# A change to a kernel

A Trainium2 kernel in raw Bass. Each change is traced through the code before it is run; then its result is given, and at the end why.

## The inputs

The reference program's inputs, by name, type and shape:

~~~text
x: float32 [8, 256, 512]
ctx_2048: float32 [8, 256, 512]
L0_attn_qkv_w: float32 [1536, 512]
L0_attn_qkv_b: float32 [1536]
L0_attn_gate_w: float32 [512, 512]
L0_attn_gate_b: float32 [512]
L0_attn_proj_w: float32 [512, 512]
L0_attn_proj_b: float32 [512]
L0_attn_norm_w: float32 [512]
L0_xattn_Wq: float32 [1024, 512]
L0_xattn_Wk: float32 [512, 128]
L0_xattn_Wv: float32 [512, 128]
L0_xattn_Wsk: float32 [512, 128]
L0_xattn_Wsv: float32 [512, 128]
L0_xattn_Wo: float32 [512, 512]
L0_ffn_base_w: float32 [512, 512]
L0_ffn_base_b: float32 [512]
L0_ffn_router_w: float32 [8, 512]
L0_ffn_router_b: float32 [8]
L0_ffn_lora_A: float32 [8, 512, 16]
L0_ffn_lora_B: float32 [8, 16, 512]
~~~

## The kernel

This version passes the check below. Parts that the changes do not touch are left out, as marked.

~~~python
from contextlib import ExitStack
import numpy as np
import concourse.bass as bass
from concourse import mybir
F32 = mybir.dt.float32
BF16 = mybir.dt.bfloat16
ALU = mybir.AluOpType
ACT = mybir.ActivationFunctionType
AX = mybir.AxisListType
P = 128
S = 32
NB, N, C = 8, 256, 512
T = N // P
KT = C // P
HA, DA = 16, 32
HT = P // DA
# ... lines 17 to 19 left out
G = HB // KVB
WIN = 64
QB = N // S
KB = N // (2 * S)
E, R = 8, 16
# ... lines 25 to 98 left out
def program(nc, d, out):
    (f_at, f_arr), (b_at, b_arr) = constants()
    ctx = ExitStack()
    with ctx:
        def sb(name, shape, dt=F32):
            return ctx.enter_context(nc.sbuf_tensor(name, shape, dt))
        class Signal:
# ... lines 106 to 112 left out
            def before(self, eng, b):
                if not (isinstance(b, int) and b == 0):
                    eng.wait_ge(self.sem, self.per * b)
# ... lines 116 to 132 left out
        eye, ones, ramp, neghalf, halfm = fc("eye"), fc("ones"), fc("ramp"), fc("neghalf"), fc("halfm")
        eyeb, rep = bc("eye"), bc("rep")
# ... lines 135 to 142 left out
        qkv_sign = sb("qkv_sign", [P, KT, 3 * C], BF16)
        proj_sign = sb("proj_sign", [P, KT, C], BF16)
        base_t = sb("base_t", [P, KT, C])
# ... lines 146 to 148 left out
        rl = sb("rl", [P, KT, E + P])
        lora_b = sb("lora_b", [P, C])
        qkv_bias = sb("qkv_bias", [P, 3 * C])
# ... lines 152 to 158 left out
        x_res = sb("x_res", [P, T, C])
        xq = sb("xq", [P, T, C], BF16)
        xq_t = sb("xq_t", [P, KT, N], BF16)
        st_a = sb("st_a", [P, 8, T])
        nat = sb("nat", [P, T, 3, C])
# ... lines 164 to 176 left out
        out_a = sb("out_a", [P, T, C])
# ... lines 178 to 198 left out
        x2 = sb("x2", [P, T, C])
        router_nat = x2[0:E, 0, :]
        x2_t = sb("x2_t", [P, KT, N])
        g_c = sb("g_c", [P, 12, T, E])
        gs_c = sb("gs_c", [P, 6, T])
        gm = sb("gm", [P, T, P])
        gm_t = sb("gm_t", [P, T, P])
        mv_c = sb("mv_c", [P, T, 2])
        rs_c = sb("rs_c", [P, 3, T])
        z_c = x2
        ps = ctx.enter_context(nc.psum_tensor("ps", [P, 8, 512], F32))
        bank = lambda k: ps[:, k, :]
        bankb = lambda k: ps[:, k, :].bitcast(BF16)
# ... lines 212 to 238 left out
        nat_here = Signal("nat_here", 6)
# ... lines 240 to 255 left out
        outa_here = Signal("outa_here", 2)
# ... lines 257 to 263 left out
        oq_here = Signal("oq_here", 1)
        pr_full = Signal("pr_full", 2)
        za_here = Signal("za_here", 2)
# ... lines 267 to 269 left out
        x1_here = Signal("x1_here", 2)
# ... lines 271 to 274 left out
        ct_here = Signal("ct_here", 2)
# ... lines 276 to 299 left out
        x2t_here = Signal("x2t_here", 2)
# ... lines 301 to 303 left out
        gm_here = Signal("gm_here", 1)
        gm_turn = Signal("gm_turn", 1)
        gmt_here = Signal("gmt_here", 1)
        x2_kept = Signal("x2_kept", 1)
        ff_full = Signal("ff_full", 2)
        zc_here = Signal("zc_here", 2)
# ... lines 310 to 326 left out
        NEXT, A, B, C_ = -1, 0, 1, 2
        def run(eng, stages, late=None, mix=None):
            def step(i):
                if late and isinstance(i, int) and i == 0:
                    late()
                if mix and isinstance(i, int) and i == 1:
                    mix()
                for lag, stage in stages:
                    if not isinstance(i, int) or 0 <= i - lag < NB:
                        stage(i - lag)
            for i in range(-1, 2):
                step(i)
            with eng.Fori(2, NB - 1) as i:
                step(i)
            for i in range(NB - 1, NB + 2):
                step(i)
        @block.sync
        def _(sp):
# ... lines 345 to 390 left out
            def a0(b):
# ... lines 392 to 398 left out
            def c2(b):
                y_here(sp, b)
                sp.dma_start(one(ov, b), z_c[:, :, :]).then_inc(y_sent.sem, 16)
# ... lines 402 to 405 left out
        def _(pool):
# ... lines 407 to 413 left out
            def a0(b):
# ... lines 415 to 428 left out
            def a1(b):
                za_here.before(pool, b)
                for t in range(T):
                    ins = pool.tensor_tensor(x_res[:, t, :], x_in[:, t, :], proj_bias[:, :], ALU.add)
                ins.then_inc(x_kept.sem, 1)
            def a3(b):
# ... lines 435 to 439 left out
                for t in range(T):
                    ins = pool.tensor_scalar(y_a[:, t, :], out_a[:, t, :], st_a[:, 5, t:t + 1], 127.0, ALU.mult, ALU.mult)
# ... lines 442 to 445 left out
                for t in range(T):
                    ins = pool.tensor_scalar(xq[:, t, :], y_a[:, t, :], MAGIC, MAGIC, ALU.add, ALU.subtract)
                ins.then_inc(o_round.sem, 1)
            def a4(b):
                va_here(pool, b)
                pool.tensor_tensor(rs_a[:, 3, :], rs_a[:, 2, :], neghalf, ALU.pow).then_inc(ra_here.sem, 1)
            def b4(b):
                vb_here(pool, b)
                pool.tensor_tensor(rs_b[:, 1, :], rs_b[:, 0, :], neghalf, ALU.pow).then_inc(rb_here.sem, 1)
            def c1(b):
                x2_turn(pool, b)
                for t in range(T):
                    ins = pool.tensor_tensor(z_c[:, t, :], x2[:, t, :], base_bias[:, :], ALU.add)
                ins.then_inc(x2_kept.sem, 1)
# ... lines 460 to 466 stand in the diff
            act.dma_start(cb[:, P:], d["const_b"][:, P:CB]).then_inc(const_in.sem, 16)
            for n in range(4):
                act.wait_ge(raw_in[n % 2].sem, 16 * (n // 2 + 1))
                if n >= 2:
                    act.wait_ge(turned.sem, n - 1)
                act.activation(sgn[n % 2], raw[n % 2], ACT.Sign).then_inc(signed.sem, 1)
            for n in range(3):
                act.wait_ge(turned.sem, n + 1)
                act.activation(qkv_sign[:, :, n * C:(n + 1) * C].rearrange("p k (j o) -> p k j o", j=4),
                               ps[:, 2 * n:2 * n + 2, :].bitcast(BF16).rearrange("p b (k j o) -> p (b k) j o", k=2, j=4),
                               ACT.Copy).then_inc(kept.sem, 1)
            act.wait_ge(turned.sem, 4)
            act.activation(proj_sign[:, :, :].rearrange("p k (j o) -> p k j o", j=4),
                           ps[:, 6:8, :].bitcast(BF16).rearrange("p b (k j o) -> p (b k) j o", k=2, j=4),
                           ACT.Copy).then_inc(kept.sem, 1)
            def late():
                act.wait_ge(turned.sem, 5)
                act.activation(rl[:, :, 0:E], ps[:, 4, 0:KT * E].rearrange("p (k e) -> p k e", e=E), ACT.Copy).then_inc(kept.sem, 1)
                act.wait_ge(turned.sem, 6)
                act.activation(base_t[:, :, :], ps[:, 4:8, :], ACT.Copy).then_inc(kept.sem, 1)
            def mix():
                act.wait_ge(mix_in.sem, 48)
                for f in range(2):
                    act.activation(wkv[:, 0:2, :, :].rearrange("p s k (r f d) -> p (s k) r f d", r=4, f=2)[:, :, :, f, :],
                                   wk_raw.rearrange("p k (f r d) -> p k f r d", f=2, r=4)[:, :, f, :, :], ACT.Copy)
# ... lines 492 to 496 left out
            def a1(b):
                xq_turn(act, b)
                pr_full.before(act, b)
                act.activation(xq_t[:, :, :].rearrange("p k (t n) -> p t k n", t=T),
                               bankb(0).rearrange("p (t k n) -> p t k n", t=T, k=KT), ACT.Copy).then_inc(xq_here.sem, 1)
            def a1_state(b):
                kv_full(act, b)
                for s in range(HT):
                    ins = act.activation(kv_bd[s * S:(s + 1) * S, :, s * S:(s + 1) * S],
                                          bank(0)[s * S:(s + 1) * S, :].rearrange("p (k n) -> p k n", k=KT)[:, :, s * S:(s + 1) * S], ACT.Copy)
                ins.then_inc(kv_here.sem, 1)
            def a1_q(b):
                qt_turn(act, b)
                act.activation(q_t[:, :, :], bank(1).rearrange("p (k n) -> p k n", k=KT), ACT.Copy).then_inc(qt_here.sem, 1)
            def a1_v(b):
                vt_turn(act, b)
                for t in range(T):
                    act.activation(v8t[t].rearrange("p (c a) d -> p a c d", a=HT),
                                   ps[:, 0:4, t * P:(t + 1) * P].rearrange("p a (c d) -> p a c d", c=4), ACT.Copy).then_inc(vt_here.sem, 1)
            def a2_m(b, t):
                m_turn(act, b, t + 1)
                act.activation(maxt_a[:, :], bankb(3)[:, 0:P], ACT.Copy).then_inc(m_here.sem, 1)
            def a2_x(b, t, strips):
                for a in strips:
# ... lines 521 to 523 left out
                    act.activation(p_a[:, a * HT:(a + 1) * HT, :], bank(a).rearrange("p (h n) -> p h n", h=HT),
                                   ACT.Exp, scale=DA ** -0.5).then_inc(pa_here.sem, 1)
            def a3_sq(b, t):
                outa_here(act, b, t + 1)
                act.activation(nat[:, t, 0, :], out_a[:, t, :], ACT.Square,
                               accum_out=st_a[:, 3, t:t + 1]).then_inc(sq_here.sem, 1)
# ... lines 530 to 536 stand in the diff
                    sa_here(act, b)
                    x2_here.before(act, b)
                    norm_apply(out_a, rs_a, 2, x1, t).then_inc(x1_here.sem, 1)
            def b4_x2(b, t):
                    sh_here(act, b)
                    y_sent.before(act, b)
                    norm_apply(x1, rs_b, 0, x2, t).then_inc(x2_here.sem, 1)
            def c2_y(b):
                sc_here(act, b)
                for t in range(T):
                    ins = norm_apply(z_c, rs_c, 0, z_c, t)
                ins.then_inc(y_here.sem, 1)
            def b1_x1(b, t):
                    x1_turn(act, b, t + 1)
                    act.activation(x1_t[:, :, t * P:(t + 1) * P], bank(6 + t).rearrange("p (k n) -> p k n", k=KT),
                                   ACT.Copy).then_inc(x1t_here.sem, 1)
            def b1_c(b, t):
                    c_turn(act, b, t + 1)
                    act.activation(c_t[:, :, t * P:(t + 1) * P], bank(6 + t).rearrange("p (k n) -> p k n", k=KT),
                                   ACT.Copy).then_inc(ct_here.sem, 1)
            def b1_k(b):
                k_full(act, b)
                for half in range(2):
                    act.activation(k_b[:, half, :, :, :].rearrange("p c s k -> p s c k"),
                                   bank(6).rearrange("p (s c k) -> p s c k", s=2, c=QB), ACT.Copy,
                                   scale=halfm[:, half:half + 1]).then_inc(k_here.sem, 1)
            def b1_v(b):
                v_full(act, b)
                act.activation(v_b[:, :, :, 0:DB], bank(7).rearrange("p (j g d) -> p j g d", j=KB, g=KVB), ACT.Copy).then_inc(v_here.sem, 1)
            def b1_q(b, n):
                q_full(act, b, n + 1)
                act.activation(q_b[:, :, 2 * n:2 * n + 2, :].rearrange("p i h q -> p h i q"),
                               bank(4 + n).rearrange("p (h i q) -> p h i q", h=2, i=QB),
                               ACT.Copy).then_inc(q_here.sem, 1)
            def b2(b, half):
                mb_turn(act, b, half + 1)
                act.activation(maxt_b[:, half, :, :], bankb(4).rearrange("p (i n) -> p i n", i=QB), ACT.Copy).then_inc(mb_here.sem, 1)
            def b3(b, m):
# ... lines 575 to 577 left out
                cols = 4 * P if j < KB - 1 else 2 * P
                for s in range(4):
                    stb_full(act, b, 4 * m + s + 1)
                    act.activation(p_b[:, j % 2, s, 0:cols], bank(4 + s)[:, 0:cols], ACT.Exp,
# ... lines 582 to 602 stand in the diff
            pe.wait_ge(eye_in.sem, 16)
            for n in range(4):
                pe.wait_ge(signed.sem, n + 1)
                for k in range(KT):
                    for j in range(4):
                        mm = pe.transpose(bankb(2 * n + k // 2)[:, (k % 2) * C + j * P:(k % 2) * C + (j + 1) * P],
                                          sgn[n % 2][:, j, k * P:(k + 1) * P], eyeb)
# ... lines 610 to 618 left out
            def late():
                pe.wait_ge(rout_in.sem, 16)
                for k in range(KT):
                    mm = pe.transpose(bank(4)[:, k * E:(k + 1) * E], router_nat[0:E, k * P:(k + 1) * P], eye[0:E, 0:E])
# ... lines 623 to 625 left out
                for k in range(KT):
                    for j in range(4):
                        mm = pe.transpose(bank(4 + k)[:, j * P:(j + 1) * P], raw[0][:, j, k * P:(k + 1) * P], eye)
                mm.then_inc(turned.sem, 1)
                pe.wait_ge(kept.sem, 6)
                pe.wait_ge(late_in.sem, LATE_IN)
            def mix():
# ... lines 633 to 640 stand in the diff
                mm.then_inc(xq_turn.sem, 1)
            def a1_qkv(b, t, which=range(3)):
                for w in which:
# ... lines 644 to 665 stand in the diff
                mm.then_inc(kv_full.sem, 1)
            def a1_v(b, t):
                if t == 0:
                    qt_here(pe, b)
                    kv_here(pe, b)
                    if not (isinstance(b, int) and b < 2):
# ... lines 672 to 674 left out
                for j in range(GRP):
                    c, a = j // HT, j % HT
                    mm = pe.transpose(bank(a)[:, (t * 4 + c) * DA:(t * 4 + c + 1) * DA],
                                      v8[a * S:(a + 1) * S, c * TOK:(c + 1) * TOK, :].rearrange("p n h -> p (n h)"),
                                      eye[a * S:(a + 1) * S, a * S:(a + 1) * S])
                mm.then_inc(vt_turn.sem, 1)
            def a2_s(b, t, quarters):
                    t8_here(pe, b)
                    if 0 in quarters:
                        if t == 0:
                            vt_here(pe, b)
                        else:
                            outa_here(pe, b, 1)
                        for a in range(HT):
# ... lines 689 to 698 left out
            def a2_m(b, t):
                    m_parts(pe, b, t + 1)
                    carried(pe, "pe")
                    pe.transpose(bankb(3)[:, 0:P], maxp_a[:, :, :].rearrange("p a s -> p (a s)"), eyeb).then_inc(m_turn.sem, 1)
            def a2_x(b, t, quarters):
                    if 0 in quarters:
                        m_here(pe, b, t + 1)
                    for c in quarters:
                        toks = slice(c * TOK, (c + 1) * TOK)
                        for a in range(HT):
                            rows = slice(a * S, (a + 1) * S)
                            pe.matmul(bank(a)[:, c * P:(c + 1) * P], sel[rows, c, :], maxt_a[rows, :], start=(c == 0), stop=False)
                        for a in range(HT):
                            rows = slice(a * S, (a + 1) * S)
                            mm = pe.matmul(bank(a)[:, c * P:(c + 1) * P], k8[rows, t, toks, :].rearrange("p n h -> p (n h)"),
                                           q8[rows, t, toks, :].rearrange("p n h -> p (n h)"), start=False, stop=(c == HT - 1))
                            if c == HT - 1:
                                mm.then_inc(st_full.sem, 1)
            def a2_v(b, t):
                    pa_here(pe, b, 4 * t + 4)
                    for c in range(4):
                        for a in range(HT):
                            pe.matmul(bank(0)[a * S:(a + 1) * S, c * P:(c + 1) * P], v8t[t][:, c * HT + a, :],
                                      p_a[:, a * HT + c, :], start=True, stop=True)
                        for a in range(HT):
                            mm = pe.matmul(bank(1)[a * S:(a + 1) * S, c * P:(c + 1) * P], ones[:, 0:S], p_a[:, a * HT + c, :],
                                           start=True, stop=True)
                    mm.then_inc(oa_full.sem, 1)
            def a2_rec(b):
                        for f in range(KT):
                            mm = pe.matmul(bank(2)[:, f * P:(f + 1) * P], q_t[:, f, :], kv_bd[:, f, :], start=True, stop=True)
                        mm.then_inc(rec_full.sem, 1)
# ... lines 731 to 752 stand in the diff
                        mm = pe.transpose(bank(6 + t)[:, k * P:(k + 1) * P], x1[:, t, k * P:(k + 1) * P], eye)
                    mm.then_inc(x1_turn.sem, 1)
            def b1_c(b):
                c_here(pe, b)
                pb_here.before(pe, b)
                for t in range(T):
                    for k in range(KT):
                        mm = pe.transpose(bank(6 + t)[:, k * P:(k + 1) * P], c_in[:, t, k * P:(k + 1) * P], eye)
                    mm.then_inc(c_turn.sem, 1)
            def b1_q(b, n, ks):
                if 0 in ks:
                    ct_here(pe, b)
                    zb_here.before(pe, b)
# ... lines 766 to 773 left out
            def b1_k(b, src):
                    if src == 0:
                        ct_here(pe, b)
# ... lines 777 to 792 left out
            def b2(b, half, pair):
# ... lines 794 to 823 left out
            def b2_max(b, half):
# ... lines 825 to 828 left out
            def b3_s(b, m):
                half, j = m // KB, m % KB
# ... lines 831 to 839 left out
                for r in range(4):
                    at = slice(r * S, r * S + 10)
                    pe.matmul(bank(4 + r)[:, 0:nb * P], side[at, j, :],
                              maxt_b[at, half, 2 * j:2 * j + nb, :].rearrange("p i (h q) -> p h i q", h=G), start=False, stop=False)
# ... lines 844 to 850 left out
            def b3_w(b, m):
                half, j = m // KB, m % KB
                pb_here(pe, b, 4 * m + 4)
                if m == 0 and not (isinstance(b, int) and b + 1 >= NB):
                    outa_here(pe, b + 1)
# ... lines 856 to 858 left out
                for n in range(2):
                    for r in range(4):
                        o = bank(2 + n)[strip[r], :].rearrange("p (h q) -> p h q", h=2)[:, :, 2 * S * j:2 * S * j + nq]
                        mm = pe.matmul(o, v_b[:, j, 4 * half + r, :], p_b[:, j % 2, r, 2 * n * nq:2 * (n + 1) * nq].rearrange("p (h q) -> p h q", h=2),
                                       start=(j == 0), stop=True, skip_group_check=True)
                mm.then_inc(pv_done.sem, 1)
            def b4(b, t, n):
                of_here(pe, b, n + 1)
                for k in (2 * n, 2 * n + 1):
# ... lines 868 to 922 stand in the diff
        def _(dve):
            for n in range(4):
                dve.wait_ge(raw_in[n % 2].sem, 16 * (n // 2 + 1))
                dve.tensor_reduce(abs_sums[:, n:n + 1], raw[n % 2], AX.XY, ALU.add, apply_absolute_value=True).then_inc(summed.sem, 1)
# ... lines 927 to 932 left out
            link0(dve.tensor_reduce(wscale[:, 2:3], bank(3)[:, 0:3], AX.X, ALU.add))
            link0(dve.tensor_copy(wscale[:, 3:4], bank(3)[:, 3:4]))
            link0(dve.tensor_scalar(wscale[:, 0:1], wscale[:, 2:3], 1.0 / (3 * C * C), 1e-5, ALU.mult, ALU.max))
            link0(dve.tensor_scalar(wscale[:, 1:2], wscale[:, 3:4], 1.0 / (C * C), 1e-5, ALU.mult, ALU.max))
            link0(dve.tensor_scalar(wscale[:, 0:2], wscale[:, 0:2], 1.0 / 127.0, None, ALU.mult))
# ... lines 938 to 940 left out
            def a0(b):
                c = ch["a1"]; c.start(dve, b)
                x_here(dve, b)
                dve.tensor_reduce(st_a[:, 7, :], x_in[:, :, :], AX.X, ALU.max, apply_absolute_value=True).then_inc(tmpa.sem, 1)
                tmpa(dve, b)
                c.link(dve.tensor_scalar(st_a[:, 0, :], st_a[:, 7, :], 1e-5, None, ALU.max))
                dve.reciprocal(st_a[:, 1, :], st_a[:, 0, :]).then_inc(a_max.sem, 1)
                c.link(dve.tensor_scalar(st_a[:, 2, :], st_a[:, 0, :], wscale[:, 0:1], None, ALU.mult))
                c.end()
# ... lines 950 to 956 stand in the diff
                    dst = (q8[:, t, :, :], k8[:, t, :, :], v8[:, :, :])[w]
                    nat_here(dve, b, 3 * t + w + 1)
                    if t and w == 2:
                        vt_turn(dve, b, 1)
                    dve.transpose(dst.rearrange("p n h -> p h n"), nat[:, t, w, :].rearrange("p (h d) -> p h d", d=DA)).then_inc(t8_here.sem, 1)
            def a2_max(b, t):
# ... lines 963 to 965 left out
                    for n in range(2):
                        s_full(dve, b, 2 * t + n + 1)
                        dve.tensor_reduce(max_a[:, 0, 2 * n:2 * n + 2, :],
                                          ps[:, 2 * n:2 * n + 2, :].rearrange("p a (c n) -> p a c n", c=HT),
                                          AX.X, ALU.max).then_inc(s_max.sem, 1)
                    s_max(dve, b, 2 * t + 2)
                    c.link(dve.tensor_scalar(piece[0], max_a[:, 0, :, :], -1.0, None, ALU.mult))
                    c.link(dve.scalar_tensor_tensor(max_a[:, 1, :, :], max_a[:, 0, :, :], -1.0, piece[0], ALU.mult, ALU.subtract))
                    c.link(dve.tensor_copy(piece[1], max_a[:, 1, :, :]))
                    dve.tensor_tensor(piece[2], max_a[:, 1, :, :], piece[1], ALU.subtract).then_inc(m_parts.sem, 1)
                    if t:
                        c.end()
            def a2_out(b, t):
# ... lines 979 to 984 stand in the diff
                    c.link(dve.transpose(out_a[:, t, :].rearrange("p (h d) -> p h d", d=DA), back(0)))
                    c.link(dve.reciprocal(rinv_a[:, :], sum_a[:, :, 0]))
                    ins = dve.tensor_tensor(out_a[:, t, :].rearrange("p (h d) -> p h d", d=DA),
                                            out_a[:, t, :].rearrange("p (h d) -> p h d", d=DA),
                                            rinv_a[:, :].unsqueeze(2).to_broadcast([P, HA, DA]), ALU.mult)
                    if t == 0:
                        ins.then_inc(outa_here.sem, 1)
# ... lines 992 to 994 left out
            def a2_rec(b):
                    out1(dve, b)
                    rec_full(dve, b)
                    dve.tensor_tensor(out_a[:, 1, :], bank(2), out_a[:, 1, :], ALU.add).then_inc(outa_here.sem, 1)
            def a3_ms(b):
                sq_here(dve, b)
                dve.tensor_scalar(rs_a[:, 0, :], st_a[:, 3, :], 1.0 / C, EPS_RMS, ALU.mult, ALU.add).then_inc(ms_here.sem, 1)
            def a3(b):
                c = ch["a3"]; c.start(dve, b)
                rms_here(dve, b)
                for t in range(T):
                    ins = dve.scalar_tensor_tensor(out_a[:, t, :], out_a[:, t, :], rs_a[:, 1, t:t + 1], norm_w[:, :], ALU.mult, ALU.mult)
                c.link(ins)
                c.link(dve.tensor_reduce(st_a[:, 7, :], out_a[:, :, :], AX.X, ALU.max, apply_absolute_value=True))
                c.link(dve.tensor_scalar(st_a[:, 4, :], st_a[:, 7, :], 1e-5, None, ALU.max))
                dve.reciprocal(st_a[:, 5, :], st_a[:, 4, :]).then_inc(b_max.sem, 1)
                c.link(dve.tensor_scalar(st_a[:, 6, :], st_a[:, 4, :], wscale[:, 1:2], None, ALU.mult))
                c.end()
# ... lines 1013 to 1019 stand in the diff
                carried(dve, "dve")
                for t in range(T):
                    ins = dve.bn_aggr(mv[:, t, :], stats[:, t, :])
                c.link(ins)
                dve.tensor_scalar(rs[:, row, :], mv[:, :, 1], EPS_LN, None, ALU.add).then_inc(here.sem, 1)
            def norm_shift(b, mv, rs, row, rstd, done):
                rstd(dve, b)
                dve.scalar_tensor_tensor(rs[:, row + 2, :], mv[:, :, 0], -1.0, rs[:, row + 1, :], ALU.mult, ALU.mult).then_inc(done.sem, 1)
            def a4_stats(b):
                c = ch["a4"]; c.start(dve, b)
                za_here(dve, b)
                norm_stats(c, out_a, mv_a, rs_a, 2, va_here)
                c.end()
            def a4(b):
                norm_shift(b, mv_a, rs_a, 2, ra_here, sa_here)
            def b2(b, half, pair, n):
                    sb_full(dve, b, 8 * half + 2 * pair + n + 1)
                    for i in ((2 * pair, 2 * pair + 1) if pair == 0 else (2 * pair,)):
                        k = 1 if pair == 0 else 2
                        cols = 2 * S * (min(i, 2) + 1)
                        ins = dve.tensor_reduce(max_b[:, half, 0, i:i + k, 2 * n:2 * n + 2],
# ... lines 1041 to 1043 left out
            def b2_max(b, half):
                c = ch["b2"]
                if half == 0:
# ... lines 1047 to 1056 left out
            half = G * QB // 2
            def b3(b, r):
# ... lines 1059 to 1064 left out
            def b3_on(b, r):
                c = ch["b3"]
# ... lines 1067 to 1070 left out
                dve.tensor_tensor(on_b[:, :, r * DB:(r + 1) * DB], o_nat[:, :, 0:DB],
                                  rinv_b[:, :].unsqueeze(2).to_broadcast([P, G * QB, DB]), ALU.mult).then_inc(on_here.sem, 1)
                if r:
                    c.end()
            def b3_of(b, n):
                        on_here(dve, b)
                        dve.transpose(o_fb[:, 2 * n:2 * n + 2, :].rearrange("p h (i q) -> p (h i) q", q=S),
                                      on_b[:, n * half:(n + 1) * half, :]).then_inc(of_here.sem, 1)
            def b4_z(b, t):
                wo_full(dve, b, t + 1)
                dve.tensor_tensor(x1[:, t, :], bank(4 + t), x1[:, t, :], ALU.add).then_inc(zb_here.sem, 1)
            def b4(b):
                c = ch["b4"]; c.start(dve, b)
# ... lines 1084 to 1086 left out
            def b4_x2(b):
                norm_shift(b, mv_b, rs_b, 0, rb_here, sh_here)
            def c1(b):
                c = ch["c1"]; c.start(dve, b)
# ... lines 1091 to 1097 stand in the diff
            def c1_top(b):
                c = ch["c1"]
# ... lines 1100 to 1106 stand in the diff
                    c.link(dve.tensor_reduce(gs_c[:, 1 + n, :], gr(at), AX.X, ALU.max))
                    c.link(dve.tensor_tensor(gr(3), gr(at), wide(1 + n), ALU.is_equal))
                    c.link(dve.tensor_tensor(gr(4), gr(3), rmp, ALU.mult))
                    c.link(dve.tensor_reduce(gs_c[:, 3, :], gr(4), AX.X, ALU.max))
                    c.link(dve.tensor_tensor(gr(6 + n), gr(4), wide(3), ALU.is_equal))
                    if n == 0:
                        c.link(dve.scalar_tensor_tensor(gr(5), gr(6), -2.0, gr(2), ALU.mult, ALU.add))
                        at = 5
                c.link(dve.tensor_tensor(gr(8), gr(6), gr(7), ALU.add))
                c.link(dve.tensor_tensor(gr(9), gr(8), gr(2), ALU.mult))
                ins = dve.tensor_reduce(gs_c[:, 4, :], gr(9), AX.X, ALU.add)
                ins.then_inc(g1.sem, 1); g1(dve, b, 1)
                dve.reciprocal(gs_c[:, 5, :], gs_c[:, 4, :]).then_inc(g1.sem, 1); g1(dve, b, 2)
                dve.scalar_tensor_tensor(gr(10), gr(9), SCALING, wide(5), ALU.mult, ALU.mult).then_inc(g1.sem, 1); g1(dve, b, 3)
                gm_turn.before(dve, b)
                for t in range(T):
                    ins = dve.tensor_tensor(gm[:, t, :].rearrange("p (e r) -> p e r", e=E), pl[:, t, E:E + P].rearrange("p (e r) -> p e r", e=E),
                                            g_c[:, 10, t, :].unsqueeze(2).to_broadcast([P, E, R]), ALU.mult)
                ins.then_inc(gm_here.sem, 1)
                c.end()
# ... lines 1127 to 1133 stand in the diff
                norm_stats(c, z_c, mv_c, rs_c, 0, vc_here)
                c.end()
            def c2_y(b):
# ... lines 1137 to 1152 stand in the diff
def kernel(**inputs):
    import ml_dtypes
    import concourse.bacc as bacc
    from concourse.bass_utils import run_bass_kernel_spmd
# ... lines 1157 to 1163 left out
    out = nc.dram_tensor("y", (NB, N, C), F32, kind="ExternalOutput").ap()
# ... lines 1165 to 1167 left out
~~~

## The check

Each version is built for the chip and then run in the instruction-level simulator with its race detector on. The run must end, and the outputs must be finite and agree with the reference within bounds. A version can fail by a data race, a semaphore race, a deadlock, NaN or inf, wrong values, a read of memory that it has not written, or a refusal by the build. The simulator fills memory that was never written with NaN and refuses most reads of bytes that still belong to an earlier tile. The race detector takes semaphore waits and drains, with what follows from them, as order. Queue order serves between TensorE's matmuls and transposes, except in the row-tile case below; on another engine it does not order a compute instruction's write after an earlier compute instruction's read, whatever the distance. It also counts as data races, when nothing orders them, two engines on one PSUM bank and 32-partition quadrant, reads included; two matmuls from different row tiles of one tiling mode into one bank and quadrant; and two Pool instructions in which different Q7 cores both read or both write the same 16 partitions, the cores being counted from each operand's start partition. A wait on an engine's compute instruction covers its earlier compute instructions. Most reads of SBUF or PSUM bytes last written under another tensor's name are refused, padding included.

## Change 1, to the kernel above

~~~diff
--- before.py
+++ after.py
@@ -460,7 +460,7 @@
             def c2(b):
                 vc_here(pool, b)
                 pool.tensor_tensor(rs_c[:, 1, :], rs_c[:, 0, :], neghalf, ALU.pow).then_inc(rc_here.sem, 1)
-            run(pool, [(A, a1), (C_, c1), (A, a3), (C_, c2), (NEXT, a0), (A, a4), (B, b4)])
+            run(pool, [(A, a3), (NEXT, a0), (A, a1), (C_, c1), (A, a4), (C_, c2), (B, b4)])
         @block.scalar
         def _(act):
             act.dma_start(cb[:, 0:P], d["const_b"][:, 0:P]).then_inc(eye_in.sem, 16)
@@ -530,7 +530,7 @@
             def a3_t(b):
                 oq_turn(act, b)
                 act.activation(xq_t[:, :, :].rearrange("p k (t n) -> p t k n", t=T),
-                               bankb(1).rearrange("p (t k n) -> p t k n", t=T, k=KT), ACT.Copy).then_inc(oq_here.sem, 1)
+                               bankb(0).rearrange("p (t k n) -> p t k n", t=T, k=KT), ACT.Copy).then_inc(oq_here.sem, 1)
             def norm_apply(z, rs, row, dst, t):
                 return act.activation(dst[:, t, :], z[:, t, :], ACT.Identity, scale=rs[:, row + 1, t:t + 1], bias=rs[:, row + 2, t:t + 1])
             def a4(b, t):
@@ -582,21 +582,21 @@
                                    scale=DB ** -0.5).then_inc(pb_here.sem, 1)
             def c1_x2(b, t):
                     x2_turn(act, b, t + 1)
-                    act.activation(x2_t[:, :, t * P:(t + 1) * P], bank(6 + t).rearrange("p (k n) -> p k n", k=KT),
+                    act.activation(x2_t[:, :, t * P:(t + 1) * P], bank(1).rearrange("p (k n) -> p k n", k=KT),
                                    ACT.Copy).then_inc(x2t_here.sem, 1)
             def c1(b):
                 lg_here(act, b)
                 act.activation(g_c[:, 2, :, :], g_c[:, 1, :, :], ACT.Exp).then_inc(ex_here.sem, 1)
             def c2(b):
                 gm_turn(act, b)
-                act.activation(gm_t[:, :, :], bank(0)[:, 0:2 * P].rearrange("p (t n) -> p t n", t=T), ACT.Copy).then_inc(gmt_here.sem, 1)
+                act.activation(gm_t[:, :, :], bank(1)[:, 0:2 * P].rearrange("p (t n) -> p t n", t=T), ACT.Copy).then_inc(gmt_here.sem, 1)
             of = lambda f, n: lambda b: f(b, n)
             of = lambda f, *n: lambda b: f(b, *n)
-            run(act, [(C_, of(c1_x2, 0)), (C_, of(c1_x2, 1)), (B, of(b1_x1, 0)), (B, of(b1_x1, 1)), (C_, c1), (A, a1_q), (A, a1_state), (A, a1_v),
+            run(act, [(B, of(b1_x1, 0)), (B, of(b1_x1, 1)), (A, a1_q), (A, a1_state), (A, a1_v),
                       (A, of(a2_m, 0)), (B, b1_k), (A, of(a2_x, 0, range(HT))), (B, of(b1_q, 0)), (B, b1_v), (A, of(a3_sq, 0)),
-                      (A, of(a2_m, 1)), (A, of(a2_x, 1, range(HT))), (B, of(b1_q, 1)), (A, of(a3_sq, 1)),
-                      (B, of(b2, 0)), (C_, c2), (A, a3_t), (B, of(b2, 1)),
-                      (B, of(b3, 0)), (B, of(b3, 1)), (NEXT, a1), (B, of(b3, 2)), (B, of(b3, 3)), (B, of(b3, 4)), (B, of(b3, 5)),
+                      (A, of(a2_m, 1)), (A, of(a2_x, 1, range(HT))), (B, of(b1_q, 1)), (A, of(a3_sq, 1)), (C_, of(c1_x2, 0)), (C_, of(c1_x2, 1)),
+                      (B, of(b2, 0)), (C_, c1), (A, a3_t), (C_, c2), (B, of(b2, 1)),
+                      (B, of(b3, 0)), (NEXT, a1), (B, of(b3, 1)), (B, of(b3, 2)), (B, of(b3, 3)), (B, of(b3, 4)), (B, of(b3, 5)),
                       (B, of(b3, 6)), (B, of(b3, 7)), (A, of(b1_c, 0)), (A, of(b1_c, 1)), (C_, c2_y), (B, of(b4_x2, 0)), (B, of(b4_x2, 1)), (A, of(a4, 0)), (A, of(a4, 1))], late, mix)
         @block.tensor
         def _(pe):
@@ -633,8 +633,7 @@
                 pe.wait_ge(mixed.sem, 1)
             def a1(b):
                 x_round(pe, b)
-                if not (isinstance(b, int) and b == 0):
-                    za_here(pe, b - 1, 1)
+                za_here.before(pe, b)
                 for t in range(T):
                     for k in range(KT):
                         mm = pe.transpose(bankb(0)[:, t * C + k * P:t * C + (k + 1) * P], xq[:, t, k * P:(k + 1) * P], eyeb)
@@ -644,22 +643,21 @@
                     n = 3 * t + w
                     if n == 0:
                         xq_here(pe, b)
-                        za_here.before(pe, b)
-                    if n >= 2:
-                        nat_here(pe, b, n - 1)
+                    else:
+                        nat_here(pe, b, n)
                     for k in range(KT):
-                        mm = pe.matmul(bank(1 - n % 2), xq_t[:, k, t * P:(t + 1) * P], qkv_sign[:, k, w * C:(w + 1) * C],
+                        mm = pe.matmul(bank(0), xq_t[:, k, t * P:(t + 1) * P], qkv_sign[:, k, w * C:(w + 1) * C],
                                        start=(k == 0), stop=(k == KT - 1))
                     mm.then_inc(qkv_full.sem, 1)
             def a1_qt(b):
                 nat_here(pe, b)
+                if not (isinstance(b, int) and b < 3):
+                    zc_here(pe, b - 3)
                 for k in range(KT):
                     mm = pe.transpose(bank(1)[:, k * P:(k + 1) * P], nat[:, 1, 0, k * P:(k + 1) * P], eye)
                 mm.then_inc(qt_turn.sem, 1)
             def a1_state(b):
                 nat_here(pe, b)
-                if not (isinstance(b, int) and b < 2):
-                    gm_here(pe, b - 2)
                 for k in range(KT):
                     mm = pe.matmul(bank(0)[:, k * P:(k + 1) * P], nat[:, 0, 1, k * P:(k + 1) * P], nat[:, 0, 2, k * P:(k + 1) * P],
                                    start=True, stop=True)
@@ -731,22 +729,20 @@
             def a3_t(b):
                 o_round(pe, b)
                 outa_here(pe, b)
-                if not (isinstance(b, int) and b < 2):
-                    zc_here(pe, b - 2, 1)
                 for t in range(T):
                     for k in range(KT):
-                        mm = pe.transpose(bankb(1)[:, t * C + k * P:t * C + (k + 1) * P], xq[:, t, k * P:(k + 1) * P], eyeb)
+                        mm = pe.transpose(bankb(0)[:, t * C + k * P:t * C + (k + 1) * P], xq[:, t, k * P:(k + 1) * P], eyeb)
                 mm.then_inc(oq_turn.sem, 1)
             def a3(b, t):
                 if t == 0:
-                    if not (isinstance(b, int) and b < 2):
-                        zc_here(pe, b - 2)
                     oq_here(pe, b)
+                else:
+                    za_here(pe, b, 1)
                 for k in range(KT):
-                    mm = pe.matmul(bank(t), xq_t[:, k, t * P:(t + 1) * P], proj_sign[:, k, :], start=(k == 0), stop=(k == KT - 1))
+                    mm = pe.matmul(bank(0), xq_t[:, k, t * P:(t + 1) * P], proj_sign[:, k, :], start=(k == 0), stop=(k == KT - 1))
                 mm.then_inc(pr_full.sem, 1)
             def b1_x1(b):
-                x2t_here.before(pe, b)
+                ct_here(pe, b)
                 for t in range(T):
                     x1_here(pe, b, t + 1)
                     for k in range(KT):
@@ -868,55 +864,49 @@
                     mm = pe.matmul(bank(4 + t), o_fb[:, k, t * P:(t + 1) * P], wo[:, k, :], start=(k == 0), stop=(k == G - 1))
                 if n:
                     mm.then_inc(wo_full.sem, 1)
-            def c1_x2(b):
-                if not (isinstance(b, int) and b + 1 >= NB):
-                    ct_here(pe, b + 1)
-                for t in range(T):
+            def c1_x2(b, t):
                     x2_here(pe, b, t + 1)
+                    if t:
+                        x2t_here(pe, b, 1)
+                    elif isinstance(b, int) and b + 2 >= NB:
+                        outa_here(pe, NB - 1)
+                    else:
+                        outa_here(pe, b + 2)
                     for k in range(KT):
-                        mm = pe.transpose(bank(6 + t)[:, k * P:(k + 1) * P], x2[:, t, k * P:(k + 1) * P], eye)
+                        mm = pe.transpose(bank(1)[:, k * P:(k + 1) * P], x2[:, t, k * P:(k + 1) * P], eye)
                     mm.then_inc(x2_turn.sem, 1)
             def c1(b):
                 x2t_here(pe, b)
-                if isinstance(b, int) and b + 2 >= NB:
-                    za_here(pe, NB - 1)
-                else:
-                    nat_here(pe, b + 2)
                 for t in range(T):
                     for k in range(KT):
-                        mm = pe.matmul(bank(0)[:, t * 256:t * 256 + E + P], x2_t[:, k, t * P:(t + 1) * P], rl[:, k, :], start=(k == 0), stop=(k == KT - 1))
+                        mm = pe.matmul(bank(1)[:, t * 256:t * 256 + E + P], x2_t[:, k, t * P:(t + 1) * P], rl[:, k, :], start=(k == 0), stop=(k == KT - 1))
                 mm.then_inc(rl_full.sem, 1)
             def c2_gates(b):
-                zc_here.before(pe, b)
-                if isinstance(b, int) and b + 2 >= NB:
-                    za_here(pe, NB - 1)
-                else:
-                    outa_here(pe, b + 2)
                 gm_here(pe, b)
                 for t in range(T):
-                    mm = pe.transpose(bank(0)[:, t * P:(t + 1) * P], gm[:, t, :], eye)
+                    mm = pe.transpose(bank(1)[:, t * P:(t + 1) * P], gm[:, t, :], eye)
                 mm.then_inc(gm_turn.sem, 1)
             def c2(b, t, half):
-                if t and half == 0:
-                    gmt_here(pe, b)
-                for k in (2 * half, 2 * half + 1):
-                    pe.matmul(bank(1 - t), x2_t[:, k, t * P:(t + 1) * P], base_t[:, k, :], start=(k == 0), stop=False)
-                if half:
+                if half == 0:
                     if t == 0:
                         gmt_here(pe, b)
-                    pe.matmul(bank(1 - t), gm_t[:, t, :], lora_b[:, :], start=False, stop=True).then_inc(ff_full.sem, 1)
+                    else:
+                        zc_here(pe, b, 1)
+                for k in (2 * half, 2 * half + 1):
+                    pe.matmul(bank(1), x2_t[:, k, t * P:(t + 1) * P], base_t[:, k, :], start=(k == 0), stop=False)
+                if half:
+                    pe.matmul(bank(1), gm_t[:, t, :], lora_b[:, :], start=False, stop=True).then_inc(ff_full.sem, 1)
             of = lambda f, n: lambda b: f(b, n)
             of = lambda f, *n: lambda b: f(b, *n)
-            run(pe, [(C_, c1_x2), (B, of(b1_q, 0, range(2))), (B, of(b1_q, 0, range(2, KT))), (B, b1_x1), (C_, c1), (B, of(b1_q, 1, range(2))), (B, of(b1_q, 1, range(2, KT))),
+            run(pe, [(B, of(b1_q, 0, range(2))), (B, of(b1_q, 0, range(2, KT))), (B, b1_x1), (B, of(b1_q, 1, range(2))), (B, of(b1_q, 1, range(2, KT))),
                      (A, a1_qt), (A, a1_state), (A, of(a1_v, 0)), (A, of(a1_v, 1)), (A, of(a2_s, 0, range(HT))),
                      (B, of(b1_k, 0)), (B, of(b1_k, 1)), (A, of(a2_m, 0)), (A, of(a2_x, 0, range(HT))), (B, of(b1_q, 0, range(KT, 6))), (B, of(b1_q, 0, range(6, 2 * KT))), (A, of(a2_v, 0)),
                      (B, b1_v), (A, of(a2_s, 1, range(HT))), (B, of(b1_q, 1, range(KT, 6))), (B, of(b1_q, 1, range(6, 2 * KT))), (A, of(a2_m, 1)), (A, of(a2_x, 1, range(HT))),
-                     (B, of(b2, 0, 0)), (A, of(a2_v, 1)), (A, a2_rec), (B, of(b2, 0, 1)), (B, of(b2, 0, 2)), (B, of(b2, 0, 3)), (C_, c2_gates),
-                     (C_, of(c2, 0, 0)), (B, of(b2_max, 0)), (C_, of(c2, 0, 1)), (B, of(b2, 1, 0)), (C_, of(c2, 1, 0)), (B, of(b2, 1, 1)),
-                     (C_, of(c2, 1, 1)), (B, of(b2, 1, 2)), (B, of(b2, 1, 3)), (A, a3_t), (A, of(a3, 0)), (B, of(b2_max, 1)), (A, of(a3, 1)),
-                     (B, of(b3_s, 0)), (NEXT, a1), (B, of(b3_s, 1)), (B, of(b3_w, 0)), (NEXT, of(a1_qkv, 0, [0])),
-                     (B, of(b3_s, 2)), (B, of(b3_w, 1)), (NEXT, of(a1_qkv, 0, [1])), (B, of(b3_s, 3)), (B, of(b3_w, 2)), (NEXT, of(a1_qkv, 0, [2])),
-                     (B, of(b3_s, 4)), (B, of(b3_w, 3)), (NEXT, of(a1_qkv, 1, [0])), (B, of(b3_s, 5)), (B, of(b3_w, 4)), (NEXT, of(a1_qkv, 1, [1])),
+                     (B, of(b2, 0, 0)), (A, of(a2_v, 1)), (A, a2_rec), (B, of(b2, 0, 1)), (B, of(b2, 0, 2)), (C_, of(c1_x2, 0)), (B, of(b2, 0, 3)), (C_, of(c1_x2, 1)),
+                     (B, of(b2_max, 0)), (C_, c1), (B, of(b2, 1, 0)), (A, a3_t), (B, of(b2, 1, 1)), (A, of(a3, 0)), (B, of(b2, 1, 2)), (A, of(a3, 1)), (B, of(b2, 1, 3)), (C_, c2_gates), (B, of(b2_max, 1)),
+                     (C_, of(c2, 0, 0)), (B, of(b3_s, 0)), (NEXT, a1), (C_, of(c2, 0, 1)), (B, of(b3_s, 1)), (B, of(b3_w, 0)), (NEXT, of(a1_qkv, 0, [0])),
+                     (B, of(b3_s, 2)), (B, of(b3_w, 1)), (NEXT, of(a1_qkv, 0, [1])), (C_, of(c2, 1, 0)), (B, of(b3_s, 3)), (B, of(b3_w, 2)), (NEXT, of(a1_qkv, 0, [2])),
+                     (B, of(b3_s, 4)), (B, of(b3_w, 3)), (NEXT, of(a1_qkv, 1, [0])), (C_, of(c2, 1, 1)), (B, of(b3_s, 5)), (B, of(b3_w, 4)), (NEXT, of(a1_qkv, 1, [1])),
                      (B, of(b3_s, 6)), (B, of(b3_w, 5)), (NEXT, of(a1_qkv, 1, [2])), (B, of(b3_s, 7)), (B, of(b3_w, 6)), (B, of(b3_w, 7)),
                      (A, b1_c), (B, of(b4, 0, 0)), (B, of(b4, 1, 0)), (B, of(b4, 0, 1)), (B, of(b4, 1, 1))], late, mix)
         @block.vector
@@ -950,7 +940,7 @@
             def a1_nat(b, t, which=range(3)):
                 for w in which:
                     qkv_full(dve, b, 3 * t + w + 1)
-                    dve.scalar_tensor_tensor(nat[:, t, w, :], bank(1 - (3 * t + w) % 2), st_a[:, 2, t:t + 1], qkv_bias[:, w * C:(w + 1) * C],
+                    dve.scalar_tensor_tensor(nat[:, t, w, :], bank(0), st_a[:, 2, t:t + 1], qkv_bias[:, w * C:(w + 1) * C],
                                              ALU.mult, ALU.add).then_inc(nat_here.sem, 1)
             def a1_t8(b, t, which):
                 for w in which:
@@ -979,6 +969,7 @@
                     c = ch["a2o"]
                     if t == 0:
                         c.start(dve, b)
+                        x1_here.before(dve, b)
                     oa_full(dve, b, t + 1)
                     back = lambda k: bank(k).rearrange("p (n h) -> p h n", h=HA)
                     c.link(dve.transpose(sum_a[:, :, :], back(1)))
@@ -1013,7 +1004,7 @@
             def a3_z(b, t):
                     x_kept(dve, b)
                     pr_full(dve, b, t + 1)
-                    dve.scalar_tensor_tensor(out_a[:, t, :], bank(t), st_a[:, 6, t:t + 1], x_res[:, t, :], ALU.mult, ALU.add).then_inc(za_here.sem, 1)
+                    dve.scalar_tensor_tensor(out_a[:, t, :], bank(0), st_a[:, 6, t:t + 1], x_res[:, t, :], ALU.mult, ALU.add).then_inc(za_here.sem, 1)
             def norm_stats(c, z, mv, rs, row, here):
                 for t in range(T):
                     c.link(dve.bn_stats(stats[:, t, :], z[:, t, :]))
@@ -1091,7 +1082,7 @@
                 rl_full(dve, b)
                 wide = lambda r: gs_c[:, r, :].unsqueeze(2).to_broadcast([P, T, E])
                 gr = lambda k: g_c[:, k, :, :]
-                pl = bank(0).rearrange("p (t n) -> p t n", t=T)
+                pl = bank(1).rearrange("p (t n) -> p t n", t=T)
                 c.link(dve.tensor_tensor(gr(0), pl[:, :, 0:E], router_bias[:, :].unsqueeze(1).to_broadcast([P, T, E]), ALU.add))
                 c.link(dve.tensor_reduce(gs_c[:, 0, :], gr(0), AX.X, ALU.max))
                 dve.tensor_tensor(gr(1), gr(0), wide(0), ALU.subtract).then_inc(lg_here.sem, 1)
@@ -1100,7 +1091,7 @@
                 wide = lambda r: gs_c[:, r, :].unsqueeze(2).to_broadcast([P, T, E])
                 gr = lambda k: g_c[:, k, :, :]
                 rmp = ramp.unsqueeze(1).to_broadcast([P, T, E])
-                pl = bank(0).rearrange("p (t n) -> p t n", t=T)
+                pl = bank(1).rearrange("p (t n) -> p t n", t=T)
                 ex_here(dve, b)
                 at = 2
                 for n in range(2):
@@ -1127,7 +1118,7 @@
             def c2_z(b, t):
                     x2_kept(dve, b)
                     ff_full(dve, b, t + 1)
-                    dve.tensor_tensor(z_c[:, t, :], bank(1 - t), z_c[:, t, :], ALU.add).then_inc(zc_here.sem, 1)
+                    dve.tensor_tensor(z_c[:, t, :], bank(1), z_c[:, t, :], ALU.add).then_inc(zc_here.sem, 1)
             def c2(b):
                 c = ch["c2"]; c.start(dve, b)
                 zc_here(dve, b)
@@ -1137,16 +1128,16 @@
                 norm_shift(b, mv_c, rs_c, 0, rc_here, sc_here)
             of = lambda f, *n: lambda b: f(b, *n)
             of = lambda f, *n: lambda b: f(b, *n)
-            run(dve, [(C_, c1), (C_, c1_top), (A, of(a1_t8, 1, (2,))), (A, of(a2_max, 0)), (A, of(a2_out, 0)), (A, of(a2_max, 1)),
-                      (B, of(b2, 0, 0, 0)), (B, of(b2, 0, 0, 1)), (A, of(a2_out, 1)), (A, a2_rec), (B, of(b2, 0, 1, 0)), (B, of(b2, 0, 1, 1)), (B, of(b2, 0, 2, 0)), (B, of(b2, 0, 2, 1)),
-                      (B, of(b2, 0, 3, 0)), (B, of(b2, 0, 3, 1)), (B, of(b2_max, 0)), (A, a3_ms), (A, a3),
-                      (B, of(b2, 1, 0, 0)), (B, of(b2, 1, 0, 1)), (B, of(b2, 1, 1, 0)), (B, of(b2, 1, 1, 1)), (C_, of(c2_z, 0)), (C_, of(c2_z, 1)), (C_, c2), (C_, c2_y),
-                      (B, of(b2, 1, 2, 0)), (B, of(b2, 1, 2, 1)), (B, of(b2, 1, 3, 0)), (B, of(b2, 1, 3, 1)), (B, of(b2_max, 1)), (NEXT, a0), (A, of(a3_z, 0)), (A, of(a3_z, 1)),
-                      (A, a4_stats),
+            run(dve, [(A, of(a1_t8, 1, (2,))), (A, of(a2_max, 0)), (A, of(a2_out, 0)), (A, of(a2_max, 1)),
+                      (B, of(b2, 0, 0, 0)), (B, of(b2, 0, 0, 1)), (A, of(a2_out, 1)), (A, a2_rec), (B, of(b2, 0, 1, 0)), (B, of(b2, 0, 1, 1)), (A, a3_ms), (B, of(b2, 0, 2, 0)), (B, of(b2, 0, 2, 1)), (A, a3),
+                      (B, of(b2, 0, 3, 0)), (B, of(b2, 0, 3, 1)), (B, of(b2_max, 0)),
+                      (B, of(b2, 1, 0, 0)), (B, of(b2, 1, 0, 1)), (C_, c1), (B, of(b2, 1, 1, 0)), (B, of(b2, 1, 1, 1)), (A, of(a3_z, 0)), (B, of(b2, 1, 2, 0)), (B, of(b2, 1, 2, 1)), (A, of(a3_z, 1)), (C_, c1_top),
+                      (B, of(b2, 1, 3, 0)), (B, of(b2, 1, 3, 1)), (B, of(b2_max, 1)), (NEXT, a0),
+                      (A, a4_stats), (C_, of(c2_z, 0)),
                       (NEXT, of(a1_nat, 0, (0,))), (NEXT, of(a1_nat, 0, (1,))), (NEXT, of(a1_nat, 0, (2,))), (NEXT, of(a1_t8, 0, (0,))), (NEXT, of(a1_t8, 0, (1,))),
-                      (B, of(b3, 0)), (B, of(b3_on, 0)), (NEXT, of(a1_nat, 1, (0,))), (NEXT, of(a1_nat, 1, (1,))), (NEXT, of(a1_nat, 1, (2,))),
+                      (B, of(b3, 0)), (B, of(b3_on, 0)), (NEXT, of(a1_nat, 1, (0,))), (C_, of(c2_z, 1)), (C_, c2), (NEXT, of(a1_nat, 1, (1,))), (NEXT, of(a1_nat, 1, (2,))),
                       (NEXT, of(a1_t8, 0, (2,))), (NEXT, of(a1_t8, 1, (0,))), (NEXT, of(a1_t8, 1, (1,))), (B, of(b3, 1)), (B, of(b3_on, 1)), (B, of(b3_of, 0)), (B, of(b3_of, 1)),
-                      (B, of(b4_z, 0)), (B, of(b4_z, 1)), (B, b4), (B, b4_x2), (A, a4)])
+                      (C_, c2_y), (B, of(b4_z, 0)), (B, of(b4_z, 1)), (B, b4), (B, b4_x2), (A, a4)])
 _INS = ["x", "ctx_2048", "L0_attn_qkv_w", "L0_attn_qkv_b", "L0_attn_proj_w", "L0_attn_proj_b", "L0_attn_norm_w",
         "L0_xattn_Wq", "L0_xattn_Wk", "L0_xattn_Wv", "L0_xattn_Wsk", "L0_xattn_Wsv", "L0_xattn_Wo",
         "L0_ffn_base_w", "L0_ffn_base_b", "L0_ffn_router_w", "L0_ffn_router_b", "L0_ffn_lora_A", "L0_ffn_lora_B"]
~~~

### Trace

1. Hunks in order.
- Pool `run`: was a1, c1, a3, c2, NEXT a0, a4, b4. It is now a3, NEXT a0, a1, c1, a4, c2, b4.
- ACT `a3_t`: reads bank 0 instead of bank 1.
- ACT `c1_x2` and `c2`: read bank 1. The ACT `run` list moves c1_x2, c1, c2 and NEXT a1.
- PE `a1`: waits `za_here.before(b)`. `a1_qkv` uses bank 0 only and waits for `nat_here` n. `a1_qt` waits for `zc_here(b-3)`. `a1_state` loses its `gm_here` wait.
- PE `a3_t` and `a3`: bank 0, with `za_here(b,1)` between the two projections. `b1_x1` waits for `ct_here(b)`.
- PE `c1_x2`, `c1`, `c2_gates`, `c2`: bank 1, with new waits. The PE list is reordered.
- DVE: `a1_nat` and `a3_z` read bank 0, `c1`, `c1_top` and `c2_z` read bank 1, `a2_out` gains `x1_here.before`. The DVE list puts both `a3_z` stages ahead of NEXT a0.

2. Pool order. With `run`, step i = 0 gives A the value 0 and NEXT the value 1; B and C are outside the range. Step -1 issues Pool a0(0). Step 0 now issues a3(0), a0(1), a1(0), a4(0). The old order was a1(0), a3(0), a0(1), a4(0). Pool a1(0) runs `pool.tensor_tensor(x_res[:, t, :], x_in[:, t, :], ...)` and raises `x_kept`. Its wait, `za_here.before(pool, 0)`, is nothing for b = 0. Can a0(1) come ahead of it?

3. The body of Pool a0 is left out. Its role is limited by printed lines. PE a1 waits `x_round(pe, b)` and transposes `xq`. The printed DVE and ACT stage lists show no stage that rounds x. Pool a3 shows the sister form: scale by a reciprocal in `st_a`, add and subtract MAGIC, write `xq`. The reciprocal for x is `st_a[:, 1, :]`, written by DVE a0 as `dve.reciprocal(st_a[:, 1, :], st_a[:, 0, :]).then_inc(a_max.sem, 1)`. Making `xq` for batch 1 therefore depends on DVE a0(1), for which `a_max` is the signal.

4. DVE order in step 0, relevant stages: a2 work, a3_ms(0), a3(0), `a3_z(0, 0)`, `a3_z(0, 1)`, then NEXT a0 = a0(1), then a4_stats(0). `a3_z` opens with `x_kept(dve, b)`, so DVE waits for Pool a1(0) before it can reach a0(1). Formerly NEXT a0 stood before `a3_z`, and Pool a1 stood ahead of everything.

5. The chain closes on itself. DVE `a3_z(0,0)` waits for `x_kept(0)`. Only Pool a1(0) raises `x_kept`. Pool a1(0) is queued behind Pool a0(1), which needs the scale for batch 1. That scale comes from DVE a0(1), queued behind DVE `a3_z(0,0)`. The Trainium skill's PSUM page describes the VectorE and GpSimdE queues as strict FIFO, so neither later instruction can overtake its blocked predecessor.

6. Could x be double buffered and break the cycle? `x_in[:, t, :]` in Pool a1 and `x_in[:, :, :]` in DVE a0 carry no index of b, inside stages that also run in `Fori`. The buffer is therefore single. This adds a second loop: loading batch 1 into `x_in` must follow Pool a1(0)'s read of batch 0, while Pool a0(1) ahead of it needs batch 1. The sync a0 wait lines are left out, but step 5 does not need them.

7. Does Pool a3(0) at the front stall before this? It needs DVE a3_ms(0) and a3(0). Both stand before `a3_z` on DVE, and DVE a3 waits only on `rms_here` from Pool's own a3. Pool a3(0) completes and the queue reaches a0(1). PE gets through a3_t(0) and a3(0,0), and raises `pr_full` to 1. `a3(0,1)` then waits for `za_here(0,1)`, which `a3_z(0,0)` never raises. NEXT a1 on PE waits for `x_round(1)`, also absent.

8. Bank 0 reuse. Is the qkv rotation ordered? n = 0 waits for `xq_here`, after ACT emptied bank 0. n = 1..5 wait for `nat_here` n, after DVE read the previous product. `a1_state` waits for all six. `a3_t` follows `outa_here(b)`, and `a3(0)` follows `oq_here`. NEXT a1 waits for the whole previous `za_here`. Each handover is covered.

9. Bank 1 reuse. For middle b = 4 on A, `c1_x2` has b = 2 and waits for `outa_here(4)`, after a2_out's reads of bank 1. The second transpose waits for `x2t_here(b,1)`, c1 for both copies, c2_gates for `gm_here`, c2(0) for `gmt_here`, and c2(1) for `zc_here(b,1)`. The next iteration's `a1_qt(5)` waits for `zc_here(2)`. For b = 0..2 no earlier C use exists. In the tail, b = 6 and 7 wait for `outa_here(7)`. All close.

10. Other moves. The `gm_here` wait dropped from `a1_state` guarded bank 0 against gate reads, which now go to bank 1. `b1_x1(b)` takes banks 6 and 7 after `ct_here(b)`, the ACT copies out of those banks. `x1_here.before` in `a2_out` keeps out_a until the previous a4 has read it. ACT c1 waits for DVE c1, which stands behind DVE b2(1,0); PE b2(1,0) does not need ACT c1. No extra cycle appears there.

11. Weighing. Bank handovers hold, and no race is visible in steps -1 and 0. The queue cycle of steps 4 and 5 arises in step 0, before any C stage exists, and no timing avoids it. The one unseen piece is the text of Pool a0, whose need for batch 1's scale follows from `x_round`, `xq` and `a_max`. The forecast is a deadlock in which DVE, Pool and PE all stop in step 0.

Verdict before the run: it deadlocks (chance of passing: 4 in 100).

### Result

The version deadlocked.

~~~text
DeadlockException: Deadlock detected!
simulate(): machine quiescent with 13 timeline(s) still parked — deadlock:
  Core 0: PL waits for DVE, DVE waits for PL.
  The program has branches, so an instruction said to be still to come may never run.
  Core 0: PL is stuck at I-180 (EventSemaphore, just before kernel.py:421): a_max (Sem119) is 1 and must be >= 2. DVE I-5077 (Reciprocal, kernel.py:937) would add 1, but comes 6 instructions after I-5067, where DVE is stuck; 2 more instructions would add to it.
  Core 0: DVE is stuck at I-5067 (EventSemaphore, just before kernel.py:1007): x_kept (Sem118) is 0 and must be >= 1. PL I-190 (TensorTensor, kernel.py:432) would add 1, but comes 8 instructions after I-180, where PL is stuck; 3 more instructions would add to it.
  Core 0: SP is stuck at I-94 (EventSemaphore, just before kernel.py:395): x_kept (Sem118) is 0 and must be >= 1. PL I-190 (TensorTensor, kernel.py:432) would add 1, but comes 8 instructions after I-180, where PL is stuck; 3 more instructions would add to it.
  Core 0: ACT is stuck at I-387 (EventSemaphore, just before kernel.py:500): xq_turn (Sem121) is 1 and must be >= 2. PE I-1518 (Matmult, kernel.py:639) would add 1, but comes 12 instructions after I-1
~~~

## Trying a fix

Step 5 found this fault. Pool at I-180 has `a_max` 1 of 2; the missing count is DVE I-5077. DVE at I-5067 has `x_kept` 0 of 1; the missing count is Pool I-190. SP at I-94 likewise lacks `x_kept`. The message is cut after ACT's wait. Pool `a1` must precede NEXT `a0`.

~~~diff
--- before.py
+++ after.py
@@ -461,5 +461,5 @@
                 vc_here(pool, b)
                 pool.tensor_tensor(rs_c[:, 1, :], rs_c[:, 0, :], neghalf, ALU.pow).then_inc(rc_here.sem, 1)
-            run(pool, [(A, a3), (NEXT, a0), (A, a1), (C_, c1), (A, a4), (C_, c2), (B, b4)])
+            run(pool, [(A, a3), (A, a1), (NEXT, a0), (C_, c1), (A, a4), (C_, c2), (B, b4)])
         @block.scalar
         def _(act):
~~~

Pool `a1(b)` now needs only the previous batch's `za_here`, so it raises `x_kept(b)` after `a3(b)`. SP can then reload `x_in`, and DVE passes both `a3_z` stages and reaches NEXT `a0`, whose `a_max` frees Pool `a0`. Pool `c1` still precedes `c2`, and `c2_z` follows DVE `a0`. The bank handovers traced in steps 8 and 9 are unaffected. The risk is a fault in left-out waits or the later C stages, which the stop in step 0 hid. Chance of passing: 85 in 100.

The patched version passed the check.

The patched version ran to the end, as forecast, and no later fault showed; it was not run on a chip. The swap cures the fault and keeps `(A, a3)` first, the new `a3_z` order and the bank moves. It gives up only the place of Pool NEXT `a0` ahead of `a1`, which could not stand. That SP then reloads `x_in` rests on left-out lines. No other place needs mending.

## Why change 1 failed

The deciding rule is from the Trainium skill's PSUM page: the ScalarE, VectorE and GpSimdE queues are strict FIFO. A wait in one queue may need an increment that stands behind a wait in another, but that second wait must not in turn need an increment that stands behind the first. Before the change, Pool had `a1` first and DVE had NEXT `a0` before `a3_z`, so neither half of the cycle existed.

On a chip. It would hang too (not run), since each in-order queue waits for an increment behind the other's blocked wait.

The trace in hindsight. The forecast of a deadlock was right. Step 5 decided it, building on steps 2 to 4, and these hold.

Steps 3 and 5 inferred the wait in Pool a0 from `x_round`, `xq` and `a_max`, its body being left out; the message confirms it. Step 6 inferred the single `x_in`; SP parked in its a0 on `x_kept` agrees with that. Pool's position bears out step 7's claim that a3(0) does not hold the queue. Step 10's remark that PE `b2(1,0)` does not need ACT c1 rested on left-out lines. The patched version keeps the bank handovers of steps 8 to 10 and passes the check.

To carry over. When stages of different batches are reordered in in-order queues, write out the first step and a middle one with batch numbers for each engine, and check that no stage stands, in its own queue, ahead of a stage whose increment another engine needs before it can serve the first. Here the first was NEXT `a0` and the second was the current batch's `a1`.
